# A change to a kernel

A Trainium2 kernel in raw Bass. Each change is traced through the code before it is run; then its result is given, and at the end why.

## The inputs

From the reference program:

~~~python
kernel_name = 'mk_rec_standalone_d1_rec_r8_f56a24'
_drawn_inputs = setup_inputs
def setup_inputs(seed: int=0):
    np.random.seed(seed)
    _w = jnp.asarray
    def _rec_inputs():
        import jax
        import jax.numpy as jnp
        _rk = jax.random.key(seed)
        r_users = jax.random.randint(jax.random.fold_in(_rk, 1), (1024,), 19, 49991, jnp.int32)
        return r_users
    r_users = _rec_inputs()
    def _L0_rec_setup():
        import jax, jax.numpy as jnp
        import numpy as np
        NUM_USERS = 6250
        NUM_ITEMS = 12500
        N_NODES = NUM_USERS + NUM_ITEMS
        NNZ = 250000
        LATENT = 64
        MINI = 16
        N_LAYERS = 3
        BATCH = 1024
        def _propagate(all_emb, rows, cols, vals):
            acc = all_emb
            x = all_emb
            for _ in range(N_LAYERS):
                x = jax.ops.segment_sum(vals[:, None] * x[cols], rows, num_segments=N_NODES)
                acc = acc + x
            return acc / (N_LAYERS + 1)
        def _upsample_nearest(x):
            idx = jnp.arange(LATENT) * MINI // LATENT
            return x[:, idx]
        key = jax.random.key(seed)
        ks = jax.random.split(key, 10)
        return {'emb_user': 0.1 * jax.random.normal(ks[0], (NUM_USERS, LATENT), jnp.float32), 'emb_item': 0.1 * jax.random.normal(ks[1], (NUM_ITEMS, LATENT), jnp.float32), 'bias_user': jnp.zeros((NUM_USERS, 1), jnp.float32), 'bias_item': jnp.zeros((NUM_ITEMS, 1), jnp.float32), 'mm_emb_user': 0.1 * jax.random.normal(ks[2], (NUM_USERS, MINI), jnp.float32), 'mm_emb_item': 0.1 * jax.random.normal(ks[3], (NUM_ITEMS, MINI), jnp.float32), 'graph_vals': jax.random.uniform(ks[4], (NNZ,), jnp.float32) / 32.0, 'users': jax.random.randint(ks[5], (BATCH,), 0, NUM_USERS, jnp.int32), 'graph_rows': jax.random.randint(ks[6], (NNZ,), 0, N_NODES, jnp.int32), 'graph_cols': jax.random.randint(ks[7], (NNZ,), 0, N_NODES, jnp.int32)}
    _L0_rec_all = _L0_rec_setup()
    _L0_rec_in = {k: v for k, v in _L0_rec_all.items() if k in ('emb_user', 'emb_item', 'bias_user', 'bias_item', 'mm_emb_user', 'mm_emb_item', 'graph_vals', 'graph_rows', 'graph_cols')}
    del _L0_rec_all
    return {'r_users': r_users, 'L0_rec_emb_user': _L0_rec_in['emb_user'], 'L0_rec_emb_item': _L0_rec_in['emb_item'], 'L0_rec_bias_user': _L0_rec_in['bias_user'], 'L0_rec_bias_item': _L0_rec_in['bias_item'], 'L0_rec_mm_emb_user': _L0_rec_in['mm_emb_user'], 'L0_rec_mm_emb_item': _L0_rec_in['mm_emb_item'], 'L0_rec_graph_vals': _L0_rec_in['graph_vals'], 'L0_rec_graph_rows': _L0_rec_in['graph_rows'], 'L0_rec_graph_cols': _L0_rec_in['graph_cols']}
def setup_inputs(seed=0):
    import zlib
    import numpy as np
    out = dict(_drawn_inputs(seed))
    spreads = {'L0_rec_bias_user': (0.0, 0.44), 'L0_rec_bias_item': (0.0, 0.1)}
    factors = {'L0_rec_emb_user': 8.0,
     'L0_rec_emb_item': 8.0,
     'L0_rec_mm_emb_user': 8.0,
     'L0_rec_mm_emb_item': 8.0,
     'L0_rec_graph_vals': 8.0}
    for name, (base, spread) in spreads.items():
        noise = np.random.default_rng([zlib.crc32(name.encode()), seed]).standard_normal(out[name].shape)
        drawn = base * np.exp(spread * noise) if base else spread * noise
        out[name] = jnp.asarray(drawn.astype(out[name].dtype))
    for name, factor in factors.items():
        out[name] = (out[name] * factor).astype(out[name].dtype)
    return out
~~~

## The kernel

This version passes the check below. Parts that the changes do not touch are left out, as marked.

~~~python
import itertools
from contextlib import ExitStack
import concourse.bass as bass
from concourse import mybir
FP32 = mybir.dt.float32
BF16 = mybir.dt.bfloat16
I32 = mybir.dt.int32
U16 = mybir.dt.uint16
U8 = mybir.dt.uint8
ALU = mybir.AluOpType
ACT = mybir.ActivationFunctionType
AX = mybir.AxisListType
P = 128
USERS, ITEMS, F, MINI = 6250, 12500, 64, 16
# ... lines 15 to 18 left out
TILES = -(-NODES // P)
# ... lines 20 to 22 left out
T = 1960
LAST_E = NNZ - (P - 1) * T
EVEN_P = (P - 1) // 16 * 16
# ... lines 26 to 32 stand in the diff
PAD = BLOCK - 1
PER_SUPER = PAD * (RUNS - 1) + CHUNK - 1
REAL = -(-(NNZ + SUPERS * PER_SUPER) // CHUNK)
DUMMIES = REAL * CHUNK - NNZ
EXTRA = DUMMIES - SUPERS * PER_SUPER
# ... lines 38 to 40 left out
MWIDE = 16 * ROWS_M
CHUNKS_M = 4 * ROWS_M
SKIP = CHUNKS_M - REAL
CH0 = SKIP // 4 * 4
CHUNKS = CHUNKS_M - CH0
BODIES = CHUNKS // 16
# ... lines 47 to 54 stand in the diff
B_LEN = (HALF - B_FIRST) * WIDE
assert CH0 % 4 == 0 and REST == 4 and 0 < B_EDGE < WIDE
OFFSET = (SKIP - CH0) * P
# ... lines 58 to 65 left out
UNITS = -(-(MOST_BLOCKS + TILES * UB) // UB)
IU = 8
ITERS = -(-UNITS // IU)
ITERS += ITERS % 2
# ... lines 70 to 76 stand in the diff
ROW = PARTS * BLOCK * F // 2 + BLOCK // 2
HROW = ROW // 2
assert POSTS % P == 0 and (POSTS // P) % 4 == 0
# ... lines 80 to 86 left out
PLACE_ONE = {9: 0, 10: 1, 0: 2, 1: 3, 2: 4, 3: 5, 4: 6, 5: 7, 6: 8, 7: 9, 8: 10}
PLACE_TWO = {16: 0, 17: 1, 11: 2, 12: 3, 13: 4, 14: 5, 15: 6, 9: 7, 10: 8, 7: 9, 8: 10}
# ... lines 89 to 106 left out
SIDE = ITEMS // 2
# ... lines 108 to 110 left out
GROUPS = [(q, min(q + 4, SIDE_TURNS)) for q in range(0, SIDE_TURNS, 4)]
# ... lines 112 to 114 left out
SPLIT = 21
SPLITS = TILES // SPLIT
assert SPLITS * SPLIT == TILES
XT = PARTS * F
# ... lines 119 to 121 left out
def build(nc, users, emb_u, emb_i, bias_u, bias_i, mm_u, mm_i, vals, rows, cols, out):
    lanes_d = nc.dram_tensor("lanes_d", [1, CHUNKS_M * CHUNK], BF16)
# ... lines 124 to 134 left out
    posts_flat = posts.rearrange("r w -> (r w)")
    with ExitStack() as ctx:
        def sb(name, shape, dt):
# ... lines 138 to 144 stand in the diff
        new3 = new[:, :].rearrange("p (t f) -> p t f", f=F)
        total3 = total[:, :].rearrange("p (t f) -> p t f", f=F)
        xparts = store[:, :].bitcast(BF16).rearrange("p (t x f) -> p t x f", x=PARTS, f=F)
        xflat = store[:, :].bitcast(BF16)
        keys = [store[:, b * MWIDE:(b + 1) * MWIDE] for b in range(2)]
# ... lines 150 to 153 left out
        cols_i = total[:, T:2 * T].bitcast(I32)
# ... lines 155 to 159 left out
        bits_a = ring[:, 2400:2400 + T].bitcast(I32)
        bits_b = ring[:, 4400:4400 + T].bitcast(I32)
# ... lines 162 to 166 left out
        edge_i = ring[0:1, 9800:9800 + EXTRA].bitcast(I32)
# ... lines 168 to 174 left out
        each, run_f, key_f = (table(1300 + a * 960, PER_SUPER) for a in range(3))
        key_n = table(4200, PER_SUPER).bitcast(I32)
# ... lines 177 to 195 left out
        bits_m = total[:, 0:MWIDE].bitcast(I32)
        lanes_b = total[:, MWIDE:MWIDE + MWIDE // 2].bitcast(BF16)
        vals_m = sb("vals_m", [P, CHUNKS, BLOCK], FP32)
        signs = vals_m[:, 0:7 * P // BLOCK, :].rearrange("p c b -> p (c b)")
        diagonals = vals_m[:, 7 * P // BLOCK:14 * P // BLOCK, :].rearrange("p c b -> p (c b)")
        lanes_m = sb("lanes_m", [P, CHUNKS, BLOCK], BF16)
        dest_m = sb("dest_m", [P, CHUNKS], I32)
        super_d = sb("super_d", [1, CHUNKS], I32)
        unit_off = ring[0:1, 3000:3000 + P * UCOLS].bitcast(I32)
# ... lines 205 to 223 stand in the diff
        lanes_c = [ring[:, 5136 + s * 8:5144 + s * 8].bitcast(BF16).rearrange("p (u e) -> p u e", e=2) for s in range(GOTS)]
        spread = [ring[:, 3088 + s * 1024:4112 + s * 1024].bitcast(BF16).rearrange("p (u l e) -> p u l e", u=IU, e=2) for s in range(2)]
        rated = new[:, 0:MT * 2 * NB].rearrange("p (m a n) -> p m a n", m=MT, a=2)
        sides = ring[:, 0:SIDE_TURNS * 2 * F].rearrange("p (q a f) -> p q a f", a=2, f=F)
        user_sums = ring[:, 6400:6400 + UTILES * F]
        ustage = ring[:, 6400:7424].rearrange("p (m o f) -> p m o f", m=MT, o=2)
# ... lines 230 to 241 stand in the diff
        ones_f = sb("ones_f", [P, P], FP32)
        zeros = sb("zeros", [P, RUNS], FP32)
# ... lines 244 to 258 left out
        psum = ctx.enter_context(nc.psum_tensor("psum", [P, 8, 512], FP32))
        joint = psum[0:SUPERS, 0, 0:TILES]
        above = psum[0:SUPERS, 1, 0:1]
# ... lines 262 to 273 left out
        s_x0 = sem("s_x0")
# ... lines 275 to 282 left out
        s_dkeys = sem("s_dkeys")
# ... lines 284 to 310 left out
        s_lanes = sem("s_lanes")
        s_lanesd = sem("s_lanesd")
        s_decoded = sem("s_decoded")
# ... lines 314 to 317 left out
        s_xr = sem("s_xr")
        s_x2 = sem("s_x2")
        s_x3 = sem("s_x3")
        s_taken = sem("s_taken")
        s_clean = sem("s_clean")
        s_idx = [sem(f"s_idx{b}") for b in range(2)]
# ... lines 324 to 326 left out
        s_hots = sem("s_hots")
        s_sent = sem("s_sent")
# ... lines 329 to 335 stand in the diff
        s_digits = sem("s_digits")
        s_power = sem("s_power")
        s_unit = sem("s_unit")
        s_slots = sem("s_slots")
        s_add = sem("s_add")
# ... lines 341 to 356 left out
        def of_side(a, g):
            first, last = GROUPS[g]
# ... lines 359 to 365 left out
        def pair(of, bit, way):
            at = (PLACE_ONE if way == 1 else PLACE_TWO)[bit]
# ... lines 368 to 396 left out
        MSTEPS_LOW = [8, 7, 6, 5, 4, 3, 2, 1, 0]
# ... lines 398 to 417 left out
        AT_LOW = (AT_M2 + len(MSTEPS_LOW)) % 2
# ... lines 419 to 422 left out
        def _(sp):
# ... lines 424 to 465 left out
            sp.dma_start(marked, places[0:CHUNKS * P, :].rearrange("(p c) o -> p (c o)", p=P)).then_inc(s_marked, 16)
            sp.wait_ge(s_row, 1)
            sp.dma_start(lasts_d.rearrange("o (p e) -> (o p) e", e=1), filled[:, CHUNKS - 1:CHUNKS]).then_inc(s_rowout, 16)
# ... lines 469 to 478 left out
            for q in range(4):
                c = slice(q * CHUNKS // 4, (q + 1) * CHUNKS // 4)
                sp.dma_start(dest_m[:, c], dest_v[:, c], allow_slow_non_contiguous=True).then_inc(s_dest, 16)
            sp.wait_ge(s_lanes, 1)
            by_row = lanes_d.rearrange("o (p e) -> (o p) e", e=WIDE)
            for a, b, s in ((0, HALF, HALF), (HALF, 2 * HALF, 0)):
                sp.dma_start(by_row[a:b, :], lanes_b[s:s + HALF, 0:WIDE]).then_inc(s_lanesd, 16)
            for h in range(2):
                sp.dma_start(by_row[P:ROWS_M, h * 1024:(h + 1) * 1024], lanes_b[h * HALF:(h + 1) * HALF, WIDE:MWIDE]).then_inc(s_lanesd, 16)
            sp.wait_ge(s_lanesd, 64)
# ... lines 489 to 505 stand in the diff
                    sp.wait_ge(s_unit, t + 1)
                    sp.sem_inc(s_sppace, 1)
# ... lines 508 to 515 left out
            sp.dma_start(item_bias[0], bias_rows[0].broadcast_to([P, SIDE])).then_inc(s_bias[0], 16)
# ... lines 517 to 519 left out
            sp.dma_start(item_bias[1], bias_rows[1].broadcast_to([P, SIDE])).then_inc(s_bias[1], 16)
# ... lines 521 to 527 left out
        def _(act):
# ... lines 529 to 570 left out
            def ahead_m(n, at):
                act.wait_ge(s_load, n)
                nc.scalar.activation(loads[1 - at], loads[at], ACT.Copy).then_inc(s_ahead, 1)
# ... lines 574 to 579 left out
            for b in range(6):
                act.wait_ge(s_turned, TN_M2 + 6 + b + 1)
                nc.scalar.activation(loads[AT_M2][:, b * 512:(b + 1) * 512], psum[:, 6 + b % 2, :], ACT.Copy).then_inc(s_lturn, 1)
# ... lines 583 to 586 left out
            for b in range(6):
                act.wait_ge(s_turned, TN_M3 + 6 + b + 1)
                nc.scalar.activation(loads[AT_M3][:, b * 512:(b + 1) * 512], psum[:, 6 + b % 2, :], ACT.Copy).then_inc(s_lturn, 1)
            act.wait_ge(s_decoded, 1)
            act.wait_ge(s_x0, 1)
            act.wait_ge(s_zeroed, 64)
            def cast_one(layer, q):
                a, b = q * SPLIT, (q + 1) * SPLIT
                nc.scalar.activation(xparts[:, a:b, 0, :], new3[:, a:b, :], ACT.Copy).then_inc(s_x1, 1)
            def cast_two(layer, q):
                a, b = q * SPLIT, (q + 1) * SPLIT
                act.wait_ge(s_xr, layer * SPLITS + q + 1)
                nc.scalar.activation(xparts[:, a:b, 1, :], rest[q % 2], ACT.Copy).then_inc(s_x2, 1)
            for layer in range(LAYERS):
                done = layer * CHUNKS
                if layer:
                    act.wait_ge(s_add, layer * ITERS + 2)
                cast_one(layer, 0)
                for q in range(SPLITS):
# ... lines 606 to 631 stand in the diff
                with act.Fori(0, ITERS // GOTS) as i:
                    for g in range(GOTS):
# ... lines 634 to 636 left out
            for g in range(len(GROUPS)):
                act.wait_ge(s_turns, g + 1)
                copy_side(lambda to, of: nc.scalar.activation(to, of, ACT.Copy), 0, g).then_inc(s_side[0], 1)
            act.wait_ge(s_uemb, 16 * MT)
            nc.scalar.activation(ustage, who_emb.rearrange("p m (o f) -> p m o f", o=1).broadcast_to([P, MT, 2, F]),
                                 ACT.Copy, scale=1.0 / (LAYERS + 1) ** 2).then_inc(s_ustage, 1)
# ... lines 643 to 649 left out
        def _(pool):
            pool.iota(iota_i[:, :], pattern=[[1, RUNS]], base=0, channel_multiplier=0).then_inc(s_const, 1)
            pool.iota(lane_i[:, :], pattern=[[1, 1]], base=0, channel_multiplier=1).then_inc(s_const, 1)
            pool.iota(unit_no[:, :], pattern=[[1, UCOLS]], base=0, channel_multiplier=UCOLS).then_inc(s_const, 1)
            pool.iota(nom_i[:, 0:RUNS], pattern=[[PAD, RUNS]], base=0, channel_multiplier=PER_SUPER).then_inc(s_const, 1)
            pool.iota(nom_i[:, RUNS:RUNS + 1], pattern=[[1, 1]], base=PER_SUPER, channel_multiplier=PER_SUPER).then_inc(s_const, 1)
# ... lines 656 to 671 left out
            for n in range(SORT_STEPS):
                if n not in OWN_MASK:
                    greater_of(n)
                if n == MARK_FIRST - 1:
                    pool.iota(order_i, pattern=[[1, CHUNKS]], base=-OFFSET - RAISE, channel_multiplier=CHUNKS).then_inc(s_orders, 1)
# ... lines 677 to 679 left out
                if 0 <= k < MARK_COLS:
                    pool.indirect_dma_start(
                        out=places[:, :], out_offset=bass.IndirectOffsetOnAxis(ap=spot_i[:, k:k + 1], axis=0),
                        in_=spot_v[:, k:k + 1], in_offset=None).then_inc(s_placed, 16)
# ... lines 684 to 694 stand in the diff
                            in_=msg[:, n, :], in_offset=None).then_inc(s_scat[h], 16)
# ... lines 696 to 702 stand in the diff
                pool.indirect_dma_start(
                    out=who_bias[:, m:m + 1], out_offset=None, in_=bias_u[:, :],
                    in_offset=bass.IndirectOffsetOnAxis(ap=who_i[:, 0, m:m + 1], axis=0)).then_inc(s_whobias, 16)
            pool.wait_ge(s_urows, 16)
            for m in range(MT):
                pool.indirect_dma_start(
                    out=who_emb[:, m, :], out_offset=None, in_=user_rows[:, :],
                    in_offset=bass.IndirectOffsetOnAxis(ap=who_i[:, 3, m:m + 1], axis=0)).then_inc(s_uemb, 16)
        @block.vector
        def _(dve):
            chain = [0]
            def link(ins):
                chain[0] += 1
                ins.then_inc(s_dve, 1)
                dve.wait_ge(s_dve, chain[0])
            nc.vector.memset(rows_i[96:P, LAST_E:T], FILL_ROW).then_inc(s_blank, 1)
            nc.vector.memset(cols_i[96:P, LAST_E:T], 0).then_inc(s_blank, 1)
            nc.vector.memset(loads[0][:, T:WIDE], 0.0)
            nc.vector.memset(loads[0][96:P, LAST_E:T], 0.0).then_inc(s_blank, 1)
            nc.vector.memset(new3[:, TILES - 1, :], 0.0)
# ... lines 723 to 730 stand in the diff
            nc.vector.tensor_copy(lane_f[:, 0:1], lane_i[:, :])
            nc.vector.tensor_copy(iota_r[:, :], iota_i[:, :])
# ... lines 733 to 736 left out
            link(nc.vector.tensor_tensor(place_i[:, 0:1], place_i[:, 0:1], place_i[:, 1:2], ALU.bitwise_or))
            link(nc.vector.tensor_scalar(gray_i[:, :], place_i[:, 0:1], 1, None, ALU.logical_shift_right))
# ... lines 739 to 745 stand in the diff
            for b in range(6):
                nc.vector.tensor_scalar(turn_i[:, b:b + 1], gray_i[:, :], b, 1, ALU.logical_shift_right, ALU.bitwise_and)
# ... lines 748 to 752 left out
            for b in range(7):
                of = turn[:, b:b + 1] if b < 6 else back[:, 1:2]
                last = nc.vector.tensor_scalar(diagonals[:, b * P:(b + 1) * P], ident[:, :], of, None, ALU.mult)
            last.then_inc(s_diagonals, 1)
# ... lines 757 to 763 stand in the diff
                if not first:
                    dve.wait_ge(s_hotused, i * 2 + (s - 1))
                of = [b[:, bass.ds(i * (2 * HG) + s * HG, HG)].rearrange("p (g o c) -> p g o c", o=1, c=2) for b in (col_b, row_b)]
                split = SUPERS * HG
                for x, a, n in ((0, 0, SUPERS), (1, split, VALUES)):
                    last = nc.vector.tensor_tensor(hots[s][:, a:a + n * HG].rearrange("p (g v c) -> p g v c", g=PAIRS, c=2),
# ... lines 770 to 776 left out
                for s in range(2):
                    hot_group(i, s, False)
# ... lines 779 to 790 stand in the diff
            nc.vector.memset(keys[0][:, T:WIDE], SENTINEL)
            dve.wait_ge(s_emb, 16 * 5)
# ... lines 793 to 795 left out
            nc.vector.tensor_tensor(new4, new4, small.broadcast_to([P, TILES * MINI, F // MINI]), ALU.add).then_inc(s_x0, 1)
# ... lines 797 to 817 left out
            nc.vector.tensor_scalar(blocks[:, 0:TILES], blocks[:, 0:TILES], 1.0 / BLOCK, None, ALU.mult).then_inc(s_blocks, 1)
            body = PAD * (RUNS - 1)
            nc.vector.tensor_tensor(key_f[:, 0:body].rearrange("p (r e) -> p r e", e=PAD),
                                    taken[:, 1:RUNS].rearrange("p (r o) -> p r o", o=1).broadcast_to([SUPERS, RUNS - 1, PAD]),
                                    each[:, 0:body].rearrange("p (r e) -> p r e", e=PAD), ALU.is_le)
            link(nc.vector.tensor_scalar(key_f[:, body:], each[:, body:], taken[:, RUNS:W], float(256 - (RUNS - 1)), ALU.is_ge, ALU.mult))
# ... lines 824 to 830 stand in the diff
            link(nc.vector.tensor_scalar(units_i, per_tile, float(UB - 1), None, ALU.add))
            link(nc.vector.tensor_scalar(units_i, units_i, UB.bit_length() - 1, None, ALU.logical_shift_right))
# ... lines 833 to 854 left out
            nc.vector.tensor_scalar(unit_word[:, :], unit_tile[:, :], float(TILES - 1), float(F),
                                    ALU.min, ALU.mult).then_inc(s_uword, 1)
# ... lines 857 to 887 left out
            def compare(n, keyed, low, high, low_to, high_to, mask, inplace=False):
# ... lines 889 to 892 left out
                for a, b, m in zip(low, high, mask):
                    last = nc.vector.tensor_tensor(m, a, b, ALU.is_gt)
                last.then_inc(s_mask, 1)
                for a, b, to in zip(low, high, low_to):
                    last = nc.vector.tensor_tensor(to, a, b, ALU.min)
                if inplace:
                    link(last)
                for a, b, to in zip(low, high, high_to):
                    last = nc.vector.tensor_tensor(to, a, b, ALU.max)
# ... lines 902 to 1003 left out
            for b in range(6):
# ... lines 1005 to 1008 left out
                nc.vector.tensor_scalar(to, of, -1.0 / (1 << LIFT) if b < 4 else 1.0, None, ALU.mult).then_inc(s_key, 1)
# ... lines 1010 to 1034 left out
            for b in range(6):
                dve.wait_ge(s_turned, TN_M2 + b + 1)
                nc.vector.tensor_copy(keys[AT_M2][:, b * 512:(b + 1) * 512], psum[:, 6 + b % 2, :]).then_inc(s_key, 1)
            for q, j in enumerate(MSTEPS_LOW):
# ... lines 1039 to 1046 stand in the diff
            dve.wait_ge(s_key, KEY_M3)
            dve.wait_ge(s_lturn, LT_M3)
# ... lines 1049 to 1055 stand in the diff
                of_rows = "p (s o k) -> p s o k"
                nc.vector.tensor_copy(flat_v[:, to].rearrange(of_rows, o=2, k=8), by_row(loads[AT_M3], p))
                nc.vector.tensor_copy(flat_l[:, to].rearrange(of_rows, o=2, k=8), by_row(bits_m, p))
                to = slice((p - P0) * 4, (e - P0) * 4)
                firsts = slice(0, 8, 4)
                last = nc.vector.tensor_copy(super_f[:, to].rearrange(of_rows, o=2, k=2), by_row(other_i, p)[0:1, :, :, firsts])
# ... lines 1062 to 1069 stand in the diff
            dve.sem_inc(s_scaled, 4)
            dve.sem_inc(s_unit, GOTS)
            dve.sem_inc(s_add, 2)
            offs = unit_off[:, :].rearrange("o (i u) -> o i u", u=IU)
            nc.vector.tensor_copy(first_off[:, :].rearrange("o (i u) -> o i u", u=1), offs[:, :, 0:1])
            nc.vector.tensor_tensor(slot_off[:, :].rearrange("o (i u) -> o i u", u=IU), offs,
                                    offs[:, :, 0:1].broadcast_to([1, P * UCOLS // IU, IU]), ALU.subtract).then_inc(s_slots, 1)
            dve.wait_ge(s_slots, 1)
            def keep_rest(layer, q):
                a, b = q * SPLIT, (q + 1) * SPLIT
                dve.wait_ge(s_x1, layer * SPLITS + q + 1)
# ... lines 1081 to 1092 stand in the diff
                dve.wait_ge(s_xr, layer * SPLITS + q + 1)
                nc.vector.tensor_tensor(xparts[:, a:b, 2, :], rest[q % 2], xparts[:, a:b, 1, :], ALU.subtract).then_inc(s_x3, 1)
            for layer in range(LAYERS):
                done = layer * CHUNKS
                dve.wait_ge(s_lanesd, 64)
# ... lines 1098 to 1100 left out
                    if q + 1 < SPLITS:
                        keep_rest(layer, q + 1)
                    third_part(layer, q)
# ... lines 1104 to 1151 stand in the diff
                    for q in range(2):
                        nc.vector.tensor_tensor(spread[s % 2][:, 4 * q:4 * q + 4, :, :],
                                                lanes_c[at_g][:, 4 * q:4 * q + 4, :].rearrange("p u (o e) -> p u o e", o=1).broadcast_to([P, 4, P, 2]),
                                                wide_lane[:, :, :].rearrange("p (o l) e -> p o l e", o=1).broadcast_to([P, 4, P, 2]),
                                                ALU.is_equal).then_inc(s_spread, 1)
                def add(i, s, at_t):
                    it = layer * ITERS + s
                    dve.wait_ge(s_unit, i * 2 + (it + GOTS + 1))
                    dve.wait_ge(s_add, i * 2 + (it + 2))
                    tiles = new[:, bass.ds(at_t, IU * F)]
                    nc.vector.tensor_tensor(tiles, tiles, psum[:, s % 2, :], ALU.add).then_inc(s_add, 1)
                def tiles_at(first, n):
                    return nc.values_load_multi_w_load_instructions(
                        first_off[0:1, bass.ds(first, n)], engines=(mybir.EngineType.DVE,), min_val=0,
                        max_val=(TILES - 1) * F, skip_runtime_bounds_check_because="the chip clamps each to (TILES - 1) * F above")[1]
                prepare(0, 0, 0)
# ... lines 1168 to 1179 stand in the diff
                for a in range(2):
                    tiles = slice(SIDE_TILES[a] + p, SIDE_TILES[a] + e)
                    nc.vector.tensor_tensor(sides[:, p:e, a, :], total3[:, tiles, :], new3[:, tiles, :], ALU.add).then_inc(s_tot, 1)
# ... lines 1183 to 1186 left out
            nc.vector.tensor_copy(users_t, psum[:, 4:6, :].rearrange("p a c -> p (a c)")).then_inc(s_u, 1)
# ... lines 1188 to 1190 left out
            for j, (c, w) in enumerate(RATINGS):
                for m in range(MT):
# ... lines 1193 to 1196 left out
                    for a in range(2):
                        last = nc.vector.tensor_tensor(rated[:, m, a, 0:w], psum[:, n % 4 * 2 + a, 0:w], item_bias[a][:, c:c + w], ALU.add)
                    last.then_inc(s_biased, 1)
        @block.tensor
        def _(pe):
# ... lines 1202 to 1205 left out
            pe.matmul(psum[:, 7, 0:3 * P], ones_f[:, :], diagonals[:, 4 * P:7 * P], start=True, stop=True).then_inc(s_signs, 1)
# ... lines 1207 to 1287 left out
            for layer in range(LAYERS):
                done = layer * CHUNKS
                if layer:
                    pe.wait_ge(s_add, layer * ITERS + 2)
                else:
                    pe.wait_ge(s_lturn, LT_M3)
                    pe.wait_ge(s_decoded, 1)
# ... lines 1295 to 1322 stand in the diff
                        slot_off[0:1, bass.ds(i * (GOTS * IU) + g * IU, IU)], engines=(mybir.EngineType.PE,), min_val=0,
                        max_val=(IU - 1) * F, skip_runtime_bounds_check_because="each tile has a unit, so that IU units in a row meet at most IU tiles")
                    pe.wait_ge(s_add, i * GOTS + (it + 1))
                    pe.matmul(psum[:, s, :], nothing[:, 0:P], nothing[:, :], start=True, stop=True, skip_group_check=True)
                    for u in range(IU):
                        if u % 4 == 0:
                            pe.wait_ge(s_spread, i * (2 * GOTS) + (it * 2 + u // 4 + 1))
# ... lines 1330 to 1333 left out
                    last.then_inc(s_unit, 1)
# ... lines 1335 to 1386 left out
~~~

## The check

Each version is built for the chip and then run in the instruction-level simulator with its race detector on. The run must end, and the outputs must be finite and agree with the reference within bounds. A version can fail by a data race, a semaphore race, a deadlock, NaN or inf, wrong values, a read of memory that it has not written, or a refusal by the build. The simulator fills memory that was never written with NaN and refuses most reads of bytes that still belong to an earlier tile.

## Change 1, to the kernel above

~~~diff
--- before.py
+++ after.py
@@ -26,7 +26,12 @@
 FILL_ROW = 255 * P
 LIFT = 24
 SENTINEL = -float(1 << 100)
-SUPERS = -(-TILES // 2)
+WAYS = 3
+SUPERS = -(-TILES // WAYS)
+assert SUPERS * WAYS == TILES
+THIRD, THIRD_BITS = 171, 9
+assert all(t * THIRD >> THIRD_BITS == t // WAYS for t in range(TILES))
+LANE_ZERO = WAYS * P // 2
 BLOCK = 4
 CHUNK = P * BLOCK
 RUNS = TILES + 2
@@ -47,8 +52,8 @@
 REST = CHUNKS - BODIES * 16
 HALVES = 2 * BODIES + 1
 HALF_LOADS = [HALVES, HALVES - 1]
-SENT_ROWS = [16 * (8 * BODIES + REST), 16 * 8 * BODIES]
-DUOS = CHUNKS // 2
+SENT_ROWS = [16 * (4 * BODIES + REST)] + 3 * [16 * 4 * BODIES]
+QUADS = CHUNKS // 4
 P0 = CH0 // 4
 B_FIRST = (2 * HALF * 1024 - DUMMIES) // WIDE
 B_EDGE = 2 * HALF * 1024 - DUMMIES - B_FIRST * WIDE
@@ -70,7 +75,7 @@
 GOTS = 4
 LOADS = [-(-(ITERS - g) // GOTS) for g in range(GOTS)]
 UNITS = ITERS * IU
-assert (ITERS - 2) % GOTS == 0
+ADD_BODIES = (ITERS - 2) // GOTS
 UCOLS = -(-UNITS // P)
 POSTS = UNITS * UB
 PARTS = 3
@@ -138,7 +143,7 @@
             return ctx.enter_context(nc.sbuf_tensor(name, shape, dt))
         def sem(name):
             return ctx.enter_context(nc.semaphore(name))
-        store = sb("store", [P, (TILES + 1) * XT // 2], FP32)
+        store = sb("store", [P, TILES * XT // 2], FP32)
         new = sb("new", [P, (TILES + IU - 1) * F], FP32)
         total = sb("total", [P, TILES * F], FP32)
         ring = sb("ring", [P, 10400], FP32)
@@ -205,19 +210,19 @@
         slot_off = sb("slot_off", [1, P * UCOLS], I32)
         first_off = sb("first_off", [1, P * UCOLS // IU], I32)
         idx = [ring[:, b * 1024:(b + 1) * 1024].bitcast(BF16) for b in range(2)]
-        hot = [ring[:, 2048 + s * 1024:3072 + s * 1024].bitcast(BF16).rearrange("p (k e) -> p k e", k=2) for s in range(2)]
+        hot = [new[:, s * WAYS * 1024:(s + 1) * WAYS * 1024].bitcast(BF16).rearrange("p (k e) -> p k e", k=WAYS) for s in range(2)]
         msg = ring[:, 4096:4096 + 16 * ROW].rearrange("p (s w) -> p s w", w=ROW)
         halves_m = ring[:, 4096:4096 + 16 * ROW].bitcast(BF16).rearrange("p (q w) -> p q w", w=2 * HROW)
         msg_parts = halves_m[:, :, 0:2 * PARTS * F].rearrange("p q (x w) -> p x q w", x=PARTS)
         msg_lanes = halves_m[:, :, 2 * PARTS * F:2 * HROW]
-        dring = ring[:, 10336:10352].bitcast(I32).rearrange("p (h e) -> p h e", h=2)
-        scaled = [new[:, s * 512:(s + 1) * 512] for s in range(2)]
+        dring = ring[:, 10336:10352].bitcast(I32).rearrange("p (h e) -> p h e", h=4)
+        scaled = [ring[:, 2048 + s * 1024:3072 + s * 1024] for s in range(2)]
         scaled_high = [scaled[s].bitcast(BF16).rearrange("p (q w t) -> p q w t", w=2 * F, t=2)[:, :, :, 1] for s in range(2)]
         scaled_byte = [[scaled[s].bitcast(U8).rearrange("p (e t) -> p e t", t=4)[:, :, t] for t in (1, 0)] for s in range(2)]
-        digits = [new[:, 1024 + s * 512:1536 + s * 512].bitcast(BF16).rearrange("p (k e) -> p k e", k=2) for s in range(2)]
-        power = [new[:, 2048 + s * 256:2304 + s * 256].bitcast(BF16) for s in range(2)]
+        digits = [new[:, 6144 + s * 1024:7168 + s * 1024].bitcast(BF16).rearrange("p (k e) -> p k e", k=2) for s in range(2)]
+        power = [new[:, 8192 + s * 512:8704 + s * 512].bitcast(BF16) for s in range(2)]
         super_f = ring[0:1, 8960:8960 + CHUNKS]
-        rest = [ring[:, s * SPLIT * F:(s + 1) * SPLIT * F].rearrange("p (t f) -> p t f", f=F) for s in range(2)]
+        rest = [ring[:, 5200 + s * SPLIT * F:5200 + (s + 1) * SPLIT * F].rearrange("p (t f) -> p t f", f=F) for s in range(2)]
         got = [of[:, s * IU * HROW:(s + 1) * IU * HROW].rearrange("p (u w) -> p u w", w=HROW) for of in (ring, store) for s in range(2)]
         got_parts = [got[s].rearrange("p u w -> p (u w)").bitcast(BF16).rearrange("p (u w) -> p u w", u=IU) for s in range(GOTS)]
         lanes_t = [got_parts[s][:, :, 2 * PARTS * F:2 * HROW] for s in range(GOTS)]
@@ -230,12 +235,12 @@
         who_emb = ring[:, 9600:10112].rearrange("p (m f) -> p m f", f=F)
         items_t = store[:, 0:SIDE]
         users_t = store[:, SIDE:SIDE + MT * P]
-        item_bias = [store[:, (TILES + 1) * XT // 2 - SIDE:(TILES + 1) * XT // 2], total[:, TILES * F - SIDE:TILES * F]]
+        item_bias = [store[:, TILES * XT // 2 - SIDE:TILES * XT // 2], total[:, TILES * F - SIDE:TILES * F]]
         iota_i = sb("iota_i", [P, RUNS], I32)
         iota_r = sb("iota_r", [P, RUNS], FP32)
         iota_l = sb("iota_l", [P, P], FP32)
         lane_i = sb("lane_i", [P, 1], I32)
-        lane_f = sb("lane_f", [P, 3], FP32)
+        lane_f = sb("lane_f", [P, 1 + WAYS], FP32)
         late = sb("late", [P, 1], FP32)
         ident = sb("ident", [P, P], FP32)
         earlier = sb("earlier", [P, SUPERS], FP32)
@@ -329,7 +334,7 @@
         s_msg = sem("s_msg")
         s_scaled = sem("s_scaled")
         s_high = sem("s_high")
-        s_scat = [sem(f"s_scat{h}") for h in range(2)]
+        s_scat = [sem(f"s_scat{h}") for h in range(4)]
         s_got = [sem(f"s_got{s}") for s in range(GOTS)]
         s_spread = sem("s_spread")
         s_laned = sem("s_laned")
@@ -489,17 +494,18 @@
             sp.wait_ge(s_decoded, 1)
             for layer in range(LAYERS):
                 done = layer * CHUNKS
-                sp.wait_ge(s_x3, (layer + 1) * SPLITS)
-                def lanes(i, h, n):
-                    for b in range(n // 4):
-                        sp.wait_ge(s_hots, i * 8 + (layer * DUOS + h * 4 + b * 2 + 2))
+                if layer:
+                    sp.wait_ge(s_unit, layer * ITERS + GOTS)
+                def lanes(i, quads):
+                    for d in range(quads):
+                        b = d % 2
+                        sp.wait_ge(s_hots, i * 4 + (layer * QUADS + d + 3))
                         sp.sem_inc(s_sppace, 1)
-                        sp.dma_start(idx[b], lanes_d[0:1, bass.ds(i * (16 * CHUNK) + (CH0 + h * 8 + b * 4) * CHUNK, 4 * CHUNK)].broadcast_to([P, 4 * CHUNK])).then_inc(s_idx[b], 16)
+                        sp.dma_start(idx[b], lanes_d[0:1, bass.ds(i * (16 * CHUNK) + (CH0 + d * 4) * CHUNK, 4 * CHUNK)].broadcast_to([P, 4 * CHUNK])).then_inc(s_idx[b], 16)
                 with sp.Fori(0, BODIES) as i:
-                    for h in range(2):
-                        lanes(i, h, 8)
-                lanes(BODIES, 0, REST)
-                for h in range(2):
+                    lanes(i, 4)
+                lanes(BODIES, REST // 4)
+                for h in range(4):
                     sp.wait_ge(s_scat[h], SENT_ROWS[h] * (layer + 1))
                 def load(i, g):
                     t = i * GOTS + (layer * ITERS + g)
@@ -606,26 +612,26 @@
                     if q + 1 < SPLITS:
                         cast_one(layer, q + 1)
                     cast_two(layer, q)
-                def refill(i, h, first, n):
+                def refill(i, h, first):
                     if layer or not first:
-                        act.wait_ge(s_scat[h], i * 128 + layer * SENT_ROWS[h])
-                    at = bass.ds(i * 16 + h * 8, n)
-                    nc.scalar.activation(dring[:, h, 0:n], dest_m[:, at], ACT.Copy)
-                    nc.scalar.activation(msg_lanes[:, h * 16:h * 16 + 2 * n, :], lanes_m[:, at, :].rearrange("p s (a e) -> p (s a) e", e=2), ACT.Copy)
-                def take_apart(i, first, pairs=8):
-                    for d in range(pairs):
+                        act.wait_ge(s_scat[h], i * 64 + layer * SENT_ROWS[h])
+                    at = bass.ds(i * 16 + h * 4, 4)
+                    nc.scalar.activation(dring[:, h, :], dest_m[:, at], ACT.Copy)
+                    nc.scalar.activation(msg_lanes[:, h * 8:h * 8 + 8, :], lanes_m[:, at, :].rearrange("p s (a e) -> p (s a) e", e=2), ACT.Copy)
+                def take_apart(i, first, quads=4):
+                    for d in range(quads):
                         s = d % 2
-                        if d % 4 == 0:
-                            refill(i, d // 4, first, min(8, 2 * pairs - 2 * d))
-                        act.wait_ge(s_scaled, i * 8 + (layer * DUOS + d + 5))
-                        nc.scalar.activation(msg_parts[:, 0, 4 * d:4 * d + 4, :], scaled_high[s], ACT.Copy).then_inc(s_high, 1)
+                        refill(i, d, first)
+                        act.wait_ge(s_scaled, i * 4 + (layer * QUADS + d + 5))
+                        nc.scalar.activation(msg_parts[:, 0, 8 * d:8 * d + 8, :], scaled_high[s], ACT.Copy).then_inc(s_high, 1)
                         for k, scale in enumerate((2.0 ** -15, 2.0 ** -23)):
                             last = nc.scalar.activation(digits[s][:, k, :], scaled_byte[s][k], ACT.Copy, scale=scale)
                         last.then_inc(s_digits, 1)
+                act.wait_ge(s_x3, (layer + 1) * SPLITS)
                 take_apart(0, True)
                 with act.Fori(1, BODIES) as i:
                     take_apart(i, False)
-                take_apart(BODIES, False, REST // 2)
+                take_apart(BODIES, False, REST // 4)
                 def copy_lanes(i, g):
                     act.wait_ge(s_got[g], i * 16 + (layer * LOADS[g] + 1) * 16)
                     nc.scalar.activation(lanes_c[g], lanes_t[g], ACT.Copy).then_inc(s_laned, 1)
@@ -684,11 +690,23 @@
             pool.wait_ge(s_zeroed, 64)
             for layer in range(LAYERS):
                 done = layer * CHUNKS
+                if layer:
+                    pool.wait_ge(s_add, layer * ITERS + 2)
+                else:
+                    pool.wait_ge(s_lanesd, 64)
+                    pool.wait_ge(s_decoded, 1)
+                    pool.wait_ge(s_x0, 1)
+                for q in range(SPLITS):
+                    a, b = q * SPLIT, (q + 1) * SPLIT
+                    if layer == 0:
+                        nc.gpsimd.tensor_copy(total3[:, a:b, :], new3[:, a:b, :]).then_inc(s_taken, 1)
+                    else:
+                        nc.gpsimd.tensor_tensor(total3[:, a:b, :], total3[:, a:b, :], new3[:, a:b, :], ALU.add).then_inc(s_taken, 1)
                 def scatter(i, chunks):
                     for n in range(chunks):
-                        h, c = n // 8, n % 8
-                        if n % 2 == 0:
-                            pool.wait_ge(s_msg, i * 8 + (layer * DUOS + n // 2 + 1))
+                        h, c = n // 4, n % 4
+                        if c == 0:
+                            pool.wait_ge(s_msg, i * 4 + (layer * QUADS + h + 1))
                         pool.sem_inc(s_pace, 1)
                         pool.indirect_dma_start(
                             out=posts[:, :], out_offset=bass.IndirectOffsetOnAxis(ap=dring[:, h, c:c + 1], axis=0),
@@ -696,7 +714,6 @@
                 with pool.Fori(0, BODIES) as i:
                     scatter(i, 16)
                 scatter(BODIES, REST)
-                pool.wait_ge(s_taken, (layer + 1) * SPLITS)
                 pool.memset(new[:, :], 0.0).then_inc(s_clean, 1)
             pool.wait_ge(s_whoidx, 1)
             for m in range(MT):
@@ -723,8 +740,7 @@
             nc.vector.memset(mini[:, TILES - 1, :], 0.0).then_inc(s_blank, 1)
             nc.vector.memset(zeros[:, :], 0.0)
             nc.vector.memset(nothing[:, :], 0.0)
-            nc.vector.memset(xparts[:, TILES, :, :], 0.0)
-            nc.vector.memset(edge_i, (SUPERS << 23) | ((RUNS - 1) << 15))
+            nc.vector.memset(edge_i, (SUPERS << 24) | ((RUNS - 1) << 16))
             link(nc.vector.memset(ones_f[:, :], 1.0))
             dve.wait_ge(s_const, 9)
             dve.sem_inc(s_blank, 1)
@@ -739,7 +755,8 @@
             nc.vector.tensor_scalar(ident[:, :], iota_l[:, :], lane_f[:, 0:1], None, ALU.is_equal)
             nc.vector.tensor_scalar(earlier[:, :], iota_l[:, 0:SUPERS], lane_f[:, 0:1], None, ALU.is_gt).then_inc(s_ready, 1)
             nc.vector.tensor_copy(wide_lane[:, :, :], iota_l[:, :].rearrange("p (l o) -> p l o", o=1).broadcast_to([P, P, 2]))
-            nc.vector.tensor_scalar(lane_f[:, 1:2], lane_f[:, 0:1], float(P), None, ALU.add)
+            for k in range(WAYS):
+                nc.vector.tensor_scalar(lane_f[:, 1 + k:2 + k], lane_f[:, 0:1], float(k * P - LANE_ZERO), None, ALU.add)
             nc.vector.tensor_scalar(late[:, :], lane_f[:, 0:1], float(SUPERS - 1), NEVER, ALU.is_equal, ALU.mult)
             nc.vector.tensor_scalar(edges[:, 0:1], lane_f[:, 0:1], 256.0, 256.0 + RUNS - 1, ALU.mult, ALU.add)
             link(nc.vector.tensor_tensor(gray_i[:, :], gray_i[:, :], place_i[:, 0:1], ALU.bitwise_xor))
@@ -757,7 +774,9 @@
             dve.wait_ge(s_rows, 48)
             dve.wait_ge(s_cols, 48)
             nc.vector.tensor_scalar(bits_a, rows_i, 7, None, ALU.logical_shift_right)
-            link(nc.vector.tensor_scalar(bits_b, cols_i, 8, None, ALU.logical_shift_right))
+            link(nc.vector.tensor_scalar(bits_b, cols_i, 7, None, ALU.logical_shift_right))
+            link(nc.vector.tensor_scalar(bits_b, bits_b, float(THIRD), None, ALU.mult))
+            link(nc.vector.tensor_scalar(bits_b, bits_b, THIRD_BITS, None, ALU.logical_shift_right))
             nc.vector.tensor_copy(row_b, bits_a)
             link(nc.vector.tensor_copy(col_b, bits_b))
             def hot_group(i, s, first):
@@ -779,12 +798,13 @@
             dve.wait_ge(s_hot, HIST)
             key_i = keys[0].bitcast(I32)
             real = key_i[:, 0:T]
-            link(nc.vector.tensor_scalar(bits_b, cols_i, 256.0 * (1 + LIFT), None, ALU.add))
-            nc.vector.tensor_scalar(real, bits_b, 8, 23, ALU.logical_shift_right, ALU.logical_shift_left)
-            nc.vector.tensor_scalar(bits_b, bits_b, 255, 7, ALU.bitwise_and, ALU.logical_shift_left)
+            link(nc.vector.scalar_tensor_tensor(cols_i, bits_b, -float(WAYS * P), cols_i, ALU.mult, ALU.add))
+            link(nc.vector.tensor_scalar(bits_b, bits_b, float(1 + LIFT // 2), None, ALU.add))
+            nc.vector.tensor_scalar(real, bits_b, 24, None, ALU.logical_shift_left)
+            nc.vector.tensor_scalar(cols_i, cols_i, 7, None, ALU.logical_shift_left)
             link(nc.vector.tensor_scalar(bits_a, rows_i, float(P), None, ALU.add))
-            link(nc.vector.tensor_tensor(real, real, bits_b, ALU.bitwise_or))
-            nc.vector.tensor_scalar(bits_b, bits_a, 7, 15, ALU.logical_shift_right, ALU.logical_shift_left)
+            link(nc.vector.tensor_tensor(real, real, cols_i, ALU.bitwise_or))
+            nc.vector.tensor_scalar(bits_b, bits_a, 7, 16, ALU.logical_shift_right, ALU.logical_shift_left)
             link(nc.vector.tensor_scalar(bits_a, bits_a, P - 1, None, ALU.bitwise_and))
             link(nc.vector.tensor_tensor(bits_a, bits_a, bits_b, ALU.bitwise_or))
             link(nc.vector.tensor_tensor(real, real, bits_a, ALU.bitwise_or))
@@ -824,7 +844,7 @@
             nc.vector.tensor_tensor(key_f[:, 0:body], key_f[:, 0:body], run_f[:, 0:body], ALU.add)
             link(nc.vector.tensor_scalar(key_f[:, body:], key_f[:, body:], edges[0:SUPERS, 0:1], None, ALU.add))
             link(nc.vector.tensor_copy(key_n, key_f))
-            nc.vector.tensor_scalar(key_n, key_n, 15, None, ALU.logical_shift_left).then_inc(s_dkeys, 1)
+            nc.vector.tensor_scalar(key_n, key_n, 16, None, ALU.logical_shift_left).then_inc(s_dkeys, 1)
             dve.wait_ge(s_x0, 1)
             nc.vector.memset(b_raw, SENTINEL).then_inc(s_dkeys, 1)
             dve.wait_ge(s_perrow, 1)
@@ -1039,8 +1059,8 @@
                 merge(n, j, 1, KEY_M2 + q, (AT_M2 + q) % 2)
                 n += 1
             dve.wait_ge(s_key, KEY_LOW)
-            link(nc.vector.tensor_scalar(bits_m, keys[AT_LOW].bitcast(I32), 7, 255, ALU.logical_shift_right, ALU.bitwise_and))
-            nc.vector.tensor_copy(lanes_b, bits_m).then_inc(s_lanes, 1)
+            link(nc.vector.tensor_scalar(bits_m, keys[AT_LOW].bitcast(I32), 7, 511, ALU.logical_shift_right, ALU.bitwise_and))
+            nc.vector.tensor_scalar(lanes_b, bits_m, -float(LANE_ZERO), None, ALU.add).then_inc(s_lanes, 1)
             for b in range(6):
                 dve.wait_ge(s_turned, TN_M3 + b + 1)
                 nc.vector.tensor_copy(keys[AT_M3][:, b * 512:(b + 1) * 512], psum[:, 6 + b % 2, :]).then_inc(s_key, 1)
@@ -1049,7 +1069,7 @@
             dve.wait_ge(s_lanes, 1)
             key_i, other_i = keys[AT_M3].bitcast(I32), keys[1 - AT_M3].bitcast(I32)
             link(nc.vector.tensor_scalar(bits_m, key_i, P - 1, None, ALU.bitwise_and))
-            link(nc.vector.tensor_scalar(other_i, key_i, 23, 255, ALU.logical_shift_right, ALU.bitwise_and))
+            link(nc.vector.tensor_scalar(other_i, key_i, 24, 255, ALU.logical_shift_right, ALU.bitwise_and))
             flat_v, flat_l = (of[:, :, :].rearrange("p c b -> p (c b)") for of in (vals_m, lanes_m))
             for p, e, s in PIECE_P:
                 to = slice((p - P0) * 16, (e - P0) * 16)
@@ -1062,8 +1082,7 @@
             link(last)
             link(nc.vector.tensor_scalar(super_f, super_f, 1.0, 0.0, ALU.subtract, ALU.max))
             link(nc.vector.tensor_scalar(super_f, super_f, float(SUPERS - 1), None, ALU.min))
-            nc.vector.tensor_scalar(super_d[:, :], super_f, float(2 * PARTS), None, ALU.mult)
-            nc.vector.memset(xparts[:, TILES, :, :], 0.0).then_inc(s_decoded, 1)
+            nc.vector.tensor_scalar(super_d[:, :], super_f, float(WAYS * PARTS), None, ALU.mult).then_inc(s_decoded, 1)
             dve.wait_ge(s_uoff, 16)
             dve.sem_inc(s_hots, 4)
             dve.sem_inc(s_sent, 2)
@@ -1081,12 +1100,6 @@
                 if q >= 2:
                     dve.wait_ge(s_x3, layer * SPLITS + q - 1)
                 nc.vector.tensor_tensor(rest[q % 2], new3[:, a:b, :], xparts[:, a:b, 0, :], ALU.subtract).then_inc(s_xr, 1)
-            def take(layer, q):
-                a, b = q * SPLIT, (q + 1) * SPLIT
-                if layer == 0:
-                    nc.vector.tensor_copy(total3[:, a:b, :], new3[:, a:b, :]).then_inc(s_taken, 1)
-                else:
-                    nc.vector.tensor_tensor(total3[:, a:b, :], total3[:, a:b, :], new3[:, a:b, :], ALU.add).then_inc(s_taken, 1)
             def third_part(layer, q):
                 a, b = q * SPLIT, (q + 1) * SPLIT
                 dve.wait_ge(s_x2, layer * SPLITS + q + 1)
@@ -1104,48 +1117,43 @@
                 dve.wait_ge(s_x3, (layer + 1) * SPLITS)
                 def scale(i, d, at):
                     by_edge = "p (e f) -> p e f"
-                    nc.vector.tensor_tensor(scaled[d % 2].rearrange(by_edge, f=F), psum[:, d % 4, :].rearrange(by_edge, f=F),
-                                            vals_m[:, bass.ds(i * 16 + 2 * at, 2), :].rearrange("p c b -> p (c b)").rearrange("p (e o) -> p e o", o=1).broadcast_to([P, 8, F]),
+                    nc.vector.tensor_tensor(scaled[d % 2].rearrange(by_edge, f=F), psum[:, 2 * d:2 * d + 2, :].rearrange("p a c -> p (a c)").rearrange(by_edge, f=F),
+                                            vals_m[:, bass.ds(i * 16 + 4 * at, 4), :].rearrange("p c b -> p (c b)").rearrange("p (e o) -> p e o", o=1).broadcast_to([P, 16, F]),
                                             ALU.mult).then_inc(s_scaled, 1)
                 def low_parts(i, d, at):
-                    g = layer * DUOS + at + 1
-                    s, q = d % 2, slice(4 * d, 4 * d + 4)
-                    dve.wait_ge(s_high, i * 8 + g)
-                    nc.vector.tensor_scalar(power[s].bitcast(U16).rearrange("p (q w) -> p q w", q=4), msg_parts[:, 0, q, :].bitcast(U16), 0xFF80, None,
+                    g = layer * QUADS + at + 1
+                    s, q = d % 2, slice(8 * d, 8 * d + 8)
+                    dve.wait_ge(s_high, i * 4 + g)
+                    nc.vector.tensor_scalar(power[s].bitcast(U16).rearrange("p (q w) -> p q w", q=8), msg_parts[:, 0, q, :].bitcast(U16), 0xFF80, None,
                                             ALU.bitwise_and).then_inc(s_power, 1)
-                    dve.wait_ge(s_power, i * 8 + g)
-                    dve.wait_ge(s_digits, i * 8 + g)
-                    nc.vector.tensor_tensor(msg_parts[:, 1:PARTS, q, :], digits[s].rearrange("p k (q w) -> p k q w", q=4),
-                                            power[s].rearrange("p (o q w) -> p o q w", o=1, q=4).broadcast_to([P, 2, 4, 2 * F]),
+                    dve.wait_ge(s_power, i * 4 + g)
+                    dve.wait_ge(s_digits, i * 4 + g)
+                    nc.vector.tensor_tensor(msg_parts[:, 1:PARTS, q, :], digits[s].rearrange("p k (q w) -> p k q w", q=8),
+                                            power[s].rearrange("p (o q w) -> p o q w", o=1, q=8).broadcast_to([P, 2, 8, 2 * F]),
                                             ALU.mult).then_inc(s_msg, 1)
-                def send(i, first, pairs=8):
-                    for d in range(pairs):
-                        h, j = d // 4, d % 4
-                        dve.wait_ge(s_sent, i * 8 + (layer * DUOS + d + 1))
+                def send(i, first, quads=4):
+                    for d in range(quads):
+                        h, b = d // 2, d % 2
+                        dve.wait_ge(s_sent, i * 4 + (layer * QUADS + d + 1))
                         if not (first and d < 2):
-                            if first and d == 2:
-                                dve.wait_ge(s_taken, layer * SPLITS + 2)
-                            scale(i, (d + 6) % 8, d - 2)
-                        if j % 2 == 0:
-                            dve.wait_ge(s_idx[j // 2], i * 32 + (layer * HALF_LOADS[j // 2] + h + 1) * 16)
-                        for k in range(2):
-                            last = nc.vector.tensor_scalar(hot[d % 2][:, k, :], idx[j // 2][:, j % 2 * 2 * CHUNK:(j % 2 + 1) * 2 * CHUNK],
-                                                           lane_f[:, k:k + 1], None, ALU.is_equal)
+                            scale(i, (d + 2) % 4, d - 2)
+                        dve.wait_ge(s_idx[b], i * 32 + (layer * HALF_LOADS[b] + h + 1) * 16)
+                        for k in range(WAYS):
+                            last = nc.vector.tensor_scalar(hot[b][:, k, :], idx[b], lane_f[:, 1 + k:2 + k], None, ALU.is_equal)
                         last.then_inc(s_hots, 1)
                         if not (first and d < 3):
-                            low_parts(i, (d + 5) % 8, d - 3)
-                        if first and d < SPLITS:
-                            take(layer, d)
+                            low_parts(i, (d + 1) % 4, d - 3)
+                dve.wait_ge(s_taken, (layer + 1) * SPLITS)
                 send(0, True)
                 with dve.Fori(1, BODIES) as i:
                     send(i, False)
-                send(BODIES, False, pairs=REST // 2)
-                low_parts(BODIES, 7, -1)
+                send(BODIES, False, quads=REST // 4)
+                low_parts(BODIES, 2, -2)
                 for d in range(2):
-                    dve.wait_ge(s_sent, (layer + 1) * DUOS + d + 1)
-                    scale(BODIES, d, d)
+                    dve.wait_ge(s_sent, (layer + 1) * QUADS + d + 1)
+                    scale(BODIES, (d + 3) % 4, d - 1)
                 for d in range(2):
-                    low_parts(BODIES, d, d)
+                    low_parts(BODIES, (d + 3) % 4, d - 1)
                 def prepare(i, s, at_g):
                     it = layer * ITERS + s
                     dve.wait_ge(s_laned, i * 2 + (it + 1))
@@ -1168,12 +1176,15 @@
                 prepare(0, 1, 1)
                 dve.wait_ge(s_clean, layer + 1)
                 add(0, 0, tiles_at(0, 1)[0])
-                with dve.Fori(0, (ITERS - 2) // GOTS) as i:
+                with dve.Fori(0, ADD_BODIES) as i:
                     at_t = tiles_at(i * GOTS + 1, GOTS)
                     for g in range(GOTS):
                         prepare(i * 2, 2 + g, (2 + g) % GOTS)
                         add(i * 2, 1 + g, at_t[g])
-                add(ITERS // 2, -1, tiles_at(ITERS - 1, 1)[0])
+                for s in range(ADD_BODIES * GOTS + 1, ITERS - 1):
+                    prepare(0, s + 1, (s + 1) % GOTS)
+                    add(0, s, tiles_at(s, 1)[0])
+                add(0, ITERS - 1, tiles_at(ITERS - 1, 1)[0])
             dve.wait_ge(s_add, LAYERS * ITERS + 2)
             nc.vector.tensor_tensor(user_sums, total[:, 0:UTILES * F], new[:, 0:UTILES * F], ALU.add).then_inc(s_tot, 1)
             for p, e in PIECES:
@@ -1295,28 +1306,27 @@
                 def supers(i, n):
                     return nc.values_load_multi_w_load_instructions(
                         super_d[0:1, bass.ds(i * 16 + n, 4)], engines=(mybir.EngineType.PE,), min_val=0,
-                        max_val=(SUPERS - 1) * 2 * PARTS, skip_runtime_bounds_check_because="the chip clamps each above")[1]
+                        max_val=(SUPERS - 1) * WAYS * PARTS, skip_runtime_bounds_check_because="the chip clamps each above")[1]
                 def sums(i, chunks=16):
                     for n in range(chunks):
-                        d, c = n // 2, n % 4
+                        d, c = n // 4, n % 4
                         if c == 0:
                             at_d = supers(i, n)
-                        if n % 2 == 0:
-                            pe.wait_ge(s_hots, i * 8 + (layer * DUOS + d + 5))
-                            pe.wait_ge(s_scaled, i * 8 + (layer * DUOS + d + 1))
+                            pe.wait_ge(s_hots, i * 4 + (layer * QUADS + d + 5))
+                            pe.wait_ge(s_scaled, i * 4 + (layer * QUADS + d + 1))
                         for b in range(BLOCK):
-                            for k in range(2):
-                                of = hot[d % 2][:, k, n % 2 * CHUNK + b * P:n % 2 * CHUNK + (b + 1) * P]
+                            for k in range(WAYS):
+                                of = hot[d % 2][:, k, c * CHUNK + b * P:c * CHUNK + (b + 1) * P]
                                 for x in range(PARTS):
-                                    last = pe.matmul(psum[:, d % 4, (n % 2 * BLOCK + b) * F:(n % 2 * BLOCK + b + 1) * F], of,
+                                    last = pe.matmul(psum[:, 2 * d + c // 2, (c % 2 * BLOCK + b) * F:(c % 2 * BLOCK + b + 1) * F], of,
                                                      xflat[:, bass.ds(at_d[c] * F + (k * XT + x * F), F)],
-                                                     start=(k == 0 and x == 0), stop=(k == 1 and x == PARTS - 1), skip_group_check=True)
-                        if n % 2 == 1:
+                                                     start=(k == 0 and x == 0), stop=(k == WAYS - 1 and x == PARTS - 1), skip_group_check=True)
+                        if c == 3:
                             last.then_inc(s_sent, 1)
                 with pe.Fori(0, BODIES) as i:
                     sums(i)
                 sums(BODIES, chunks=REST)
-                pe.wait_ge(s_scaled, (layer + 1) * DUOS + 4)
+                pe.wait_ge(s_scaled, (layer + 1) * QUADS + 4)
                 def add_up(i, g):
                     s, it = g % 2, layer * ITERS + g
                     _, at_u = nc.values_load_multi_w_load_instructions(
~~~

### Trace

1. Hunks in order.
- Constants: `WAYS = 3`, `SUPERS`, `THIRD`, `LANE_ZERO`, `SENT_ROWS`, `QUADS`, `ADD_BODIES`.
- `store` shrinks by 96 columns. `hot` moves to `new`, `digits` and `power` move within `new`, `scaled` to ring 2048:4096, `rest` to ring 5200:7888. `dring` becomes 4 by 4, `lane_f` gets four columns, and there are four `s_scat`.
- SP loads one `idx` per quad; `s_x3` gives way to `s_unit`.
- ACT refills per quad. Pool does the total takes and drops its `s_taken` wait.
- DVE: new key layout, shifted lanes, quad pipeline, add tail. PE: three ways, two banks per quad.

2. Geometry. TILES = 147, so SUPERS = 49 and the assert holds. PER_SUPER = 3*148+511 = 955. REAL = ceil(296795/512) = 580, DUMMIES = 46960, EXTRA = 165. The six 512-wide load slices suggest MWIDE = 3072, ROWS_M = 192, CHUNKS_M = 768. That gives SKIP = CH0 = 188, CHUNKS = 580, BODIES = 36, REST = 4, QUADS = 145. With WIDE = 2048 and HALF = 64, B_EDGE = 84112 - 83968 = 144, nonzero. The sizing lines are left out, but the asserts fit.

3. Do the key fields collide? `real` holds the super plus 13 at bit 24, the run at bits 16 to 23, the lane (below 384, nine bits) at 7 to 15, and the row lane at 0 to 6. The run is at most 148. Multiplying by 2^-24 subtracts 24 from the exponent, which is 12 at bit 24, so super+1 remains. This matches `edge_i` (49<<24) and `key_n` (256*(s+1)+run, shifted by 16). The smallest exponent is 2, so there are no denormals. A fill row gives 256<<16, bit 24, already set in 13, as 256<<15 was already set in 25. The fields agree.

4. Is the arithmetic exact? 146*171 = 24966, and the excess of 171/512 over 1/3 is at most 0.1 in total, so t//3 is right. `cols_i - 384*super` stays in 0..383. `bits_b` is linked before each dependent use. Lanes minus 192 lie in -192..191, exact in bf16, and `lane_f[:, 1+k]` is lane + 128k - 192. Exact.

5. `bits_b` must now survive from before the histogram until after `dve.wait_ge(s_hot, HIST)`; it used to be recomputed. Its bytes are ring 4400:6360. The placement of `hots`, `row_b` and `col_b` is left out, so no overlap is shown. `lane_f[:, 2:3]` now holds a way constant, and no printed line used that column otherwise. Both remain hidden risks without a printed contradiction.

6. Space in `new`: hot 0:6144, digits 6144:8192, power 8192:9216, of 9856 columns. A hot way holds 2048 bf16, four chunks. `digits` is 2 by 1024 bf16 and `power` is 1024. For `xflat`, the last column is 432*64+384+128+64 = 28224 = 147*192, exactly the shrunk store. The bias slice starts at 14112-6250 = 7862, above the 7274 end of `users_t`.

7. Can hot overwrite x too early? The Pool takes read `new` and raise `s_taken`. DVE waits `(layer + 1) * SPLITS` on it and also on `s_x3`, and only then runs `send`. ACT writes digits only after `s_scaled`, raised after both. Pool's layer 0 takes write `total`, which held `bits_m` and `lanes_b`; waits on `s_lanesd` 64 and `s_decoded` cover those readers. Later layers wait for every add. Closed.

8. Pool memset of `new` without its old wait. The last scatter waits `s_msg` of quad 144, which DVE raises after reading digits and power. PE's hot reads precede `s_scaled`, and the takes precede `s_taken`, which DVE awaited. The add waits `s_clean`. Closed.

9. SP's early idx loads. In layer 0, `s_hots >= 3` needs DVE's `sem_inc(s_hots, 4)`, after the decode, and `rest` no longer lies there. Later, `s_unit >= layer*ITERS+4` means all units are finished, so `got` in ring 0:3088 is free. It also covers quad 144 and the next layer's quad 145 both using idx[0]. Within a layer, quad g waits g+3, meaning quad g-2 has used that idx. Counts for b=0 and b=1 are 73 and 72, matching `HALF_LOADS`.

10. Quad pipeline. Quad g has hot[g%2] after `s_sent >= g+1` (start 2): quad g-2 is summed. PE waits hots g+5 (start 4, so quad g is built) and scaled g+1, so quad g-4 has left banks 2d and 2d+1. DVE scales g-2 after the same sent wait. The Trainium skill's PSUM page says `first_mm` clears a bank's bits but not its data; each output's nine matmuls are consecutive, so finished neighbours survive.

11. `scaled` reuse: iteration t scales t-2 after the previous iteration's `low_parts` waited for the digits of t-4, the same buffer. ACT overwrites digits for g only after scale(g), issued after low_parts(g-2) read them. Closed.

12. Tail. Send at body 36 scales 142, builds hot 144 and runs low 141. Then comes low 142; scale 143 after sent 146; scale 144 after 147; then lows 143 and 144. Physical indices are 2, 3, 0, all matching. Vals start at 576-4 = 572 and then 576. PE waits scaled 149 = 145+4. No cycle.

13. Scatter and refill: each h gets four scatters per body, 64 counts. Body 1 waits 64, the tail waits 2304 for h=0, and layer 1 waits 2368, equal to `SENT_ROWS[0]`. DVE reaches the msg slice through `s_high`, after the refill. `rest` lies over msg, but ACT waits all of `s_x3` before `take_apart`; in later layers the old scatters finished before the got loads. `lanes_c` ends at 5168, below 5200.

14. Add tail. If ITERS%4 is 2, the printed range is empty and the final add has the old waits. If it is 0, two extra steps run, each preparing s+1 before adding s. The final add uses psum[:, 1], ITERS being even. The leftover handling of SP, ACT and PE is left out; `LOADS` is already general.

15. Forecast: the riskiest printed access is hot and digits over `new`, closed by `dve.wait_ge(s_taken, (layer + 1) * SPLITS)` and the `s_msg` chain. The doubts left are the unseen placement of the histogram buffers and the unseen loop leftovers. The change should pass.

Verdict before the run: it passes the check (chance of passing: 82 in 100).

### Result

The version passed the check. It also gave the right result on a Trainium2 chip.

## Why change 1 passed

A near version failed with a data race:

~~~text
RaceCondition: Single-core race (core 0)
READ(ring) without proper synchronization with prior op WRITE(ring) which is Activation instruction #452, but this READ is only synchronized with Activation instructions through #450.
Prior Instruction I-1818 : ACT Activation out=[dt.bfloat16@ring_set+8576:[[20800, 128], [386, 8], [1, 2]]] in=[dt.bfloat16@lanes_m_set:[[2320, 128], [1, 16]], 0, 1, 0] func=ActivationFunctionType.Copy 
[cut]
~~~

From that version to this one:

~~~diff
--- before.py
+++ after.py
@@ -628,5 +628,5 @@
                             last = nc.scalar.activation(digits[s][:, k, :], scaled_byte[s][k], ACT.Copy, scale=scale)
                         last.then_inc(s_digits, 1)
-                act.wait_ge(s_x2, (layer + 1) * SPLITS)
+                act.wait_ge(s_x3, (layer + 1) * SPLITS)
                 take_apart(0, True)
                 with act.Fori(1, BODIES) as i:
~~~

The change moves `rest` to ring columns 5200:7888, inside `msg`, which starts at 4096. In the old layout `rest` lay at 0:2688, apart from `msg`, so ACT's refill needed no wait for readers of `rest`. Now `act.wait_ge(s_x3, (layer + 1) * SPLITS)` orders it: `third_part` raises `s_x3` when its read of `rest[q % 2]` completes, and ACT's first `refill` comes after all seven.

The near version waits on `s_x2`, which ACT itself raises when it writes part 1. That says nothing about DVE's last read of `rest`. Its message names an ACT write at bf16 offset 8576, which is column 4288, the first of the `msg_lanes`. Eight rows of step 386 reach element 11279; the row at 10506 (column 5253) already lies in `rest[0]`, 5200:6544. With SPLITS = 7, the last split q = 6 uses `rest[0]`. The reader is cut from the message; it is likely `third_part` of q = 6. It is synchronized through Activation #450, likely the last `cast_two`; the `dring` copy and the `msg_lanes` copy (#452) follow.

The deciding rule comes from code and message: a writer on another engine that reuses bytes must be ordered after their last read, here by a wait on the last reader's increment; an earlier producer's does not order it.

The trace in hindsight. The forecast was right. Step 13 closed the real risk: "`rest` lies over msg, but ACT waits all of `s_x3` before `take_apart`"; the near run confirms that line is needed. Step 15 instead named hot and digits over `new` as the riskiest access. Recounted: 580 chunks (also the message's `lanes_m` row of 2320), 145 quads, 28224 = 147*192, `SENT_ROWS[0]` 2368, scaled 149. Step 2 rested on inferred sizes, step 5 on the unseen placement of the histogram buffers, step 14 on unseen SP, ACT and PE loop leftovers. The passed check and the right chip result settle these doubts for this version and its inputs.

To carry over. When a change moves a scratch buffer onto bytes that another engine refills, check that the refill waits on the semaphore raised by the buffer's last reader, or on a later one that covers that read, since one raised by the refilling engine's own earlier writes does not order that read.
